# A change to a kernel

A Trainium2 kernel in raw Bass. Each change is traced through the code before it is run; then its result is given, and at the end why.

## The inputs

From the reference program:

~~~python
kernel_name = 'mk_decoder_preln_d1_seqx_r8_90b70a'
~~~

The reference program's inputs, by name, type and shape:

~~~text
x: float32 [8, 56, 128]
ctx_1024: float32 [8, 1500, 128]
L0_attn_W_kv: float32 [128, 32]
L0_attn_g_kv: float32 [32]
L0_attn_W_kdec: float32 [32, 128]
L0_attn_W_vdec: float32 [32, 128]
L0_attn_W_q: float32 [128, 64]
L0_attn_W_qdec: float32 [64, 128]
L0_attn_W_krope: float32 [128, 512]
L0_attn_W_qrope: float32 [64, 512]
L0_attn_W_o: float32 [128, 128]
L0_xattn_projection: float32 [32, 128]
L0_ffn_W_router: float32 [128, 8]
L0_ffn_W_up: float32 [8, 128, 512]
L0_ffn_W_down: float32 [8, 512, 128]
L0_ffn_W_sh_up: float32 [128, 512]
L0_ffn_W_sh_down: float32 [512, 128]
~~~

## The kernel

This version passes the check below. Parts that the changes do not touch are left out, as marked.

~~~python
from contextlib import ExitStack
import concourse.bass as bass
from concourse import mybir
import numpy as np
F32 = mybir.dt.float32
F32R = mybir.dt.float32r
U32 = mybir.dt.uint32
ALU = mybir.AluOpType
ACT = mybir.ActivationFunctionType
AX_X = mybir.AxisListType.X
B, T, D = 8, 56, 128
H, HD, RD = 16, 8, 32
KVR, QR = 32, 64
L, M = 1500, 32
E, HID = 8, 512
LN_EPS, RMS_EPS, XN_EPS, TOPK_EPS = 1e-5, 1e-6, 1e-6, 1e-6
SLOT = 64
PAIRS = B // 2
QK = HD + RD
HP = H // 2
VW = HD + 1
NT = B * T
GR = 4
CT = -(-L // 128)
GL = CT * 32
CW = D + 2
RING = 3
CHUNKS = HID // 128
NCH = (E + 1) * CHUNKS
PIECE = 6
# ... lines 31 to 41 stand in the diff
COL = {}
for _k, _n in W128.items():
    COL[_k] = (sum(v for v in list(W128.values())[:len(COL)]), _n)
N_X = W128["xpad"]
N_A = N_X + sum(W128[k] for k in ("ident", "wkv", "wq", "proj"))
N_W = sum(W128.values())
def decoder_layer(nc, pack128, wqcat, pack32, ctx_nat, ctx_tr, w_up, w_down, share, out):
    with ExitStack() as stack:
        def sb(name, shape, dt=F32):
            return stack.enter_context(nc.sbuf_tensor(name, shape, dt))
        def sem(name):
            return stack.enter_context(nc.semaphore(name))
        pk = sb("pk", [128, N_W])
        identr = sb("identr", [128, 128], F32R)
        maskr = sb("maskr", [128, T], F32R)
        wqc = sb("wqc", [2 * QR, H * QK // 2])
        wq2 = sb("wq2", [128, 2, QR])
        p32 = sb("p32", [KVR, 2 * H * HD + 1])
# ... lines 60 to 66 stand in the diff
        rstd = sb("rstd", [128, 3, PAIRS])
        mhalf = sb("mhalf", [128, PAIRS])
        y1 = sb("y1", [128, PAIRS, 128])
        yT = sb("yT", [128, PAIRS, 128])
        qcT = sb("qcT", [2 * QR, PAIRS, 128])
        kvss = sb("kvss", [128, PAIRS])
        kvms = sb("kvms", [128, PAIRS])
        kvrs = sb("kvrs", [128, PAIRS])
        kvnT = sb("kvnT", [KVR, PAIRS, 128])
        vv = sb("vv", [128, B, HP, 2 * VW])
# ... lines 77 to 83 left out
        pr = sb("pr", [128, HP, 2, SLOT])
# ... lines 85 to 96 left out
        hh, hl = sb("hh", [128, 4, NT], F32R), sb("hl", [128, 4, NT], F32R)
        den = sb("den", [128, 2])
        x2 = sb("x2", [128, PAIRS, 128])
# ... lines 100 to 107 left out
        sel = sb("sel", [128, 5, PAIRS, E])
        RA = stack.enter_context(nc.psum_tensor("RA", [128, 2, 512], F32))
        RB = stack.enter_context(nc.psum_tensor("RB", [128, 2, 512], F32))
        M0 = stack.enter_context(nc.psum_tensor("M0", [128, 512], F32))
        X0 = stack.enter_context(nc.psum_tensor("X0", [128, 512], F32))
        C0 = stack.enter_context(nc.psum_tensor("C0", [128, 512], F32))
        K0 = stack.enter_context(nc.psum_tensor("K0", [128, 512], F32))
        cb = craw[:, 0:E * NT].rearrange("p (e t) -> p e t", e=E)
        hf = craw[:, E * NT:(E + 4) * NT].rearrange("p (k t) -> p k t", k=4)
        rl = [a[:, :, :].rearrange("p h d -> p (h d)")[:, 0:NT] for a in rt]
        ot = qT[:, :, :].rearrange("p j t -> p (j t)")[:, 0:2 * NT].rearrange("p (k t) -> p k t", k=2)
# ... lines 119 to 125 stand in the diff
        ctxn = craw[:, RING * GR * GL:].rearrange("p (r d) -> p r d", r=RING)
        ctxtv = craw[:, 0:RING * GR * GL].rearrange("p (r g t) -> p r g t", r=RING, g=GR)
# ... lines 128 to 136 stand in the diff
            return n if n < AHEAD else n - AHEAD
        def span(n):
            return slice(0, DONE) if n < AHEAD else slice(DONE, NT) if piece(n) < AHEAD else slice(0, NT)
        def low_count(n):
# ... lines 141 to 146 stand in the diff
            a, n = COL[name]
            return pk[:, a:a + n]
# ... lines 149 to 163 stand in the diff
        def _(sp):
# ... lines 165 to 170 stand in the diff
                sp.dma_start(ctxtv[:, b % RING, :, :], ctx_tr[b]).then_inc(s_ct[b % RING], 16)
            def context_n(b):
                if b >= RING:
                    sp.wait_ge(S["ck"], b - RING + 1)
                sp.dma_start(ctxn[:, b % RING, :], ctx_nat[b]).then_inc(s_cn[b % RING], 16)
            def weights(k):
# ... lines 177 to 184 stand in the diff
            for b in range(1, B):
                context_t(b)
                context_n(b)
                for _ in range((0, 2, 0, 2, 1, 2, 1, 3)[b]):
                    weights(k)
                    k += 1
            assert k == 2 * NPC - 1
# ... lines 192 to 203 stand in the diff
            def slots(a, b):
                return a[:, b // 2, (b % 2) * SLOT:(b % 2) * SLOT + SLOT]
            def ctx_scores(b):
                pe.wait_ge(s_ct[b % RING], 16 * (b // RING + 1))
                if b >= 1:
                    pe.wait_ge(S["rf"], b)
                for g in range(GR):
                    mm = pe.matmul(C0[M * g:M * (g + 1), 0:GL], col("proj"), ctxtv[:, b % RING, g, :], start=True, stop=True)
                mm.then_inc(S["cs"], 1)
            def ctx_sums(b, half):
# ... lines 214 to 218 left out
                for j in range(half * CT // 2, (half + 1) * CT // 2):
                    g = j % GR
                    mm = pe.matmul(K0[M * g:M * (g + 1), 0:D + 1], rft[:, b % 2, j, :], tiles(b)[:, j, 0:D + 1],
                                   start=(j < GR), stop=(j >= CT - GR))
                if half == 1:
                    mm.then_inc(S["ck"], 1)
            def keep_warm(n):
                for _ in range(n):
                    pe.matmul(K0[:, 0:128], ident, ident, start=True, stop=True)
            def queries(p):
                if p >= 1:
                    pe.wait_ge(S["sub"], 2 * p)
                for g in range(2):
                    mm = pe.matmul(RA[:, g, 0:8 * QK], qcT[g * QR:(g + 1) * QR, p, :], wqc[g * QR:(g + 1) * QR, :], start=True, stop=True)
                mm.then_inc(S["pq"], 1)
            def key_heads(g):
                return RB[:, g, 0:8 * QK].rearrange("p (h d) -> p h d", h=8)
            def queries_turned(p):
                if p == 0:
                    pe.wait_ge(S["pads"], 2)
                pe.wait_ge(S["qadd"], p + 1)
                pe.wait_ge(S["rq"], 3 * (p + 1))
                for j in range(HP):
                    mm = pe.transpose(RA[:, j // 4, (j % 4) * 128:(j % 4 + 1) * 128],
                                      qtok[:, 2 * j:2 * j + 2, :].rearrange("p h d -> p (h d)"), ident)
                mm.then_inc(S["qtp"], 1)
            def rope_keys(p):
                if p >= 1:
                    pe.wait_ge(S["pT"], 2 * p)
                for g in range(2):
                    mm = pe.matmul(key_heads(g)[:, :, HD:QK], yT[:, p, :], col("krope")[:, g * 256:(g + 1) * 256], start=True, stop=True)
                return mm
            def content_keys(p):
                for g in range(2):
                    mm = pe.matmul(key_heads(g)[:, :, 0:HD], kvnT[:, p, :], p32[:, g * 64:(g + 1) * 64], start=True, stop=True)
                mm.then_inc(S["pk"], 1)
            def heads_turned(p):
                pe.wait_ge(S["atn"], p + 1)
                pe.transpose(M0[:, 144:272], at[:, :, :].rearrange("p h d -> p (h d)"), ident).then_inc(S["atp"], 1)
            def attn_out(p):
                pe.wait_ge(S["atT"], p + 1)
                pe.matmul(M0[:, 272:400], atT[:, :], col("wo"), start=True, stop=True).then_inc(S["wo"], 1)
            def y2_transpose(p):
# ... lines 262 to 264 left out
                pe.transpose(X0[:, 0:128], y2[:, :], ident).then_inc(S["y2tp"], 1)
            def query_features(p):
                pe.wait_ge(S["y2T"], p + 1)
                pe.wait_ge(S["pj"], 2)
                pe.matmul(X0[:, 128:256], proj4[:, :, :].rearrange("p g m -> p (g m)"), y2T[:, :], start=True, stop=True).then_inc(S["rfqp"], 1)
            def cross_out(p):
                pe.wait_ge(S["rfq"], p + 1)
                pe.wait_ge(S["kvs"], 2 * p + 2)
                for i in range(2):
                    mm = pe.matmul(X0[i * SLOT:(i + 1) * SLOT, 256:256 + D + 1], rfq[:, i * SLOT:(i + 1) * SLOT],
                                   kvs[:, 2 * p + i, :], start=True, stop=True)
                mm.then_inc(S["xo"], 1)
            def y3_transpose(p):
                pe.wait_ge(S["y3"], p + 1)
                pe.transpose(X0[:, 0:128], y3[:, :], ident).then_inc(S["y3tp"], 1)
            pe.wait_ge(S["pads"], 1)
            for _ in range(WARM):
                pe.matmul(K0[:, :], vv[:, 0:2, :, :].rearrange("p b j d -> p (b j d)")[:, 0:128],
                          vv[:, :, :, :].rearrange("p b j d -> p (b j d)")[:, 0:512], start=True, stop=True)
            def y1_transpose(p):
# ... lines 285 to 296 stand in the diff
            query_latents(0, 1).then_inc(S["qcp"], 1)
            pe.wait_ge(s_inB, 64)
            rope_keys(0).then_inc(S["pk"], 1)
            pe.wait_ge(S["qcT"], 1)
            queries(0)
            pe.wait_ge(S["kvcp"], 1)
            ctx_scores(0)
            pe.wait_ge(S["kvn"], 1)
            latents_turned(0).then_inc(S["kvtp"], 1)
            for p in range(1, PAIRS):
                mm = y1_transpose(p)
            mm.then_inc(S["yT"], 1)
            pe.wait_ge(S["kvnT"], 1)
            pe.wait_ge(S["rk"], 2)
            content_keys(0)
            pe.wait_ge(S["qc"], 2)
            for p in range(1, PAIRS):
                mm = pe.matmul(M0[:, p * KVR:(p + 1) * KVR], yT[:, p, :], col("wkv"), start=True, stop=True)
            mm.then_inc(S["kvtok"], 1)
            def values():
                pe.wait_ge(S["kvnT"], 2)
                wv = p32[:, H * HD:2 * H * HD].rearrange("p (j o d) -> p j o d", j=HP, o=2)
                for b in range(B):
                    for o in range(2):
                        mm = pe.matmul(M0[64 * o:64 * o + 64, b * 64:(b + 1) * 64], slots(kvnT, b), wv[:, :, o, :],
                                       start=True, stop=True)
                mm.then_inc(S["v"], 1)
            for p in range(PAIRS):
                if p == 0:
                    pe.wait_ge(S["rk"], 3)
                for j in range(HP):
                    if j % (HP // 2) == 0:
                        if p == 0:
                            pe.wait_ge(S["kadd0"], 1 + j // (HP // 2))
                        else:
                            pe.wait_ge(S["kadd"], 2 * p - 1 + j // (HP // 2))
                    mm = pe.transpose(RB[:, j // 4, (j % 4) * 128:(j % 4 + 1) * 128],
                                      ktok[:, 2 * j:2 * j + 2, :].rearrange("p h d -> p (h d)"), ident)
                    if j % (HP // 2) == HP // 2 - 1:
                        mm.then_inc(S["ktp"], 1)
# ... lines 337 to 343 left out
                if p == 0:
                    queries_turned(0)
                    query_latents(1, PAIRS).then_inc(S["qcp"], 1)
                if p >= 1:
                    pe.wait_ge(S["qT"], p + 1)
                else:
                    pe.wait_ge(S["qTv"], 1)
                    pe.wait_ge(S["idm"], 2)
                for o in range(2):
                    if p == 0 and o == 1:
                        pe.wait_ge(S["qT"], 1)
                    pe.matmul(RA[:, o, 0:HP * T], identr[:, :], maskr[:, :].unsqueeze(1).broadcast_to([128, HP, T]),
                              start=True, stop=False)
                for o in range(2):
                    r = slice(64 * o, 64 * o + SLOT)
                    for j in range(HP):
                        if o == 0 and j % (HP // 2) == 0:
                            pe.wait_ge(S["kT"], 2 * p + 1 + j // (HP // 2))
                        for i in range(2):
                            mm = pe.matmul(RA[i * SLOT:(i + 1) * SLOT, o, j * T:(j + 1) * T],
# ... lines 364 to 388 stand in the diff
                for j in range(HP):
                    mm = pe.transpose(RB[:, j // 4, (j % 4) * 128:(j % 4 + 1) * 128],
                                      pr[:, j, :, :].rearrange("p o t -> p (o t)"), ident)
# ... lines 392 to 397 stand in the diff
                if p == 0:
                    pe.wait_ge(S["vv"], 1)
                if p >= 1:
                    pe.wait_ge(S["x1"], p)
                for j in range(HP):
                    if j % (HP // 2) == 0:
                        pe.wait_ge(S["pT"], 2 * p + 1 + j // (HP // 2))
                    for i in range(2):
                        mm = pe.matmul(M0[i * SLOT:(i + 1) * SLOT, j * 2 * VW:(j + 1) * 2 * VW],
                                       pT[:, j, i * SLOT:(i + 1) * SLOT], vv[:, 2 * p + i, j, :], start=True, stop=True)
                mm.then_inc(S["pv"], 1)
# ... lines 409 to 422 left out
            def up_high(c, b0, b1):
                if c % PIECE == 0:
                    pe.wait_ge(S["wl"], c // PIECE + 1)
# ... lines 426 to 428 left out
            def up(c):
                if c >= UB:
                    pe.wait_ge(S["h"], nth(c - UB) + 1)
                up_high(c, 0, B)
                up_low(c, 0, B).then_inc(S["up"], 1)
            def router(p):
                return pe.matmul(M0[:, p * E:(p + 1) * E], y3T[:, p, :], col("router"), start=True, stop=True)
            def down(n):
                c, t = piece(n), span(n)
                e, j = divmod(c, CHUNKS)
                if j == 0 and e >= 2:
                    pe.wait_ge(S["acc0"], 1) if e == 2 else pe.wait_ge(S["ot"], e - 2)
                if c % PIECE == 0:
                    pe.wait_ge(S["wl"], NPC + c // PIECE + 1)
                pe.wait_ge(S["hh"], n + 1)
                bank = obank[e % 2][:, t]
                last = j == CHUNKS - 1
                product_high(bank, wdh[:, c, :], wdl[:, c, :], hh[:, c % 4, t], j == 0 and n != nth(0))
                wait_low(pe, n)
                mm = product_low(bank, wdh[:, c, :], hl[:, c % 4, t], last)
                if n >= AHEAD:
                    mm.then_inc(S["dn"], 1)
# ... lines 451 to 454 left out
            for c in range(4):
                mm = up_low(c, 0, done)
                if c < AHEAD:
                    mm.then_inc(S["up"], 1)
# ... lines 459 to 462 left out
            pe.wait_ge(S["kvs"], B)
            keep_warm(WARM_RFQ)
            cross_out(p)
            for n in range(AHEAD - 1):
                down(n)
            keep_warm(WARM_Y3)
            y3_transpose(p)
            down(AHEAD - 1)
            pe.wait_ge(S["y3T"], 2 * PAIRS)
            router(p).then_inc(S["lg"], 1)
            for c in range(4):
                up_high(c, done, B)
                if c == 0:
                    pe.wait_ge(S["y3l"], PAIRS)
# ... lines 477 to 487 stand in the diff
                    pe.wait_ge(S["cmb"], 1)
# ... lines 489 to 502 stand in the diff
                act.wait_ge(S[after], n)
                act.activation(dst, src, ACT.Copy, scale=scale).then_inc(S[done], 1)
            def flat(a):
                return a.rearrange("p a b -> p (a b)")
            def ctx_exp(b):
                act.wait_ge(S["cs"], b + 1)
                if b >= 1:
                    act.wait_ge(S["rft"], b)
                act.activation(rf[:, :], C0[:, 0:GL], ACT.Exp,
                               scale=float(D) ** -0.5).then_inc(S["rf"], 1)
            def ctx_kv(b):
# ... lines 514 to 522 stand in the diff
            def query_exp(p):
                act.wait_ge(S["rfqp"], p + 1)
# ... lines 525 to 537 stand in the diff
                if p >= 1:
                    act.wait_ge(S["sc"], 2 * p)
                copy(flat(qT[:, :, :]), flat(RA[:, :, :]), "qtp", p + 1, "qT")
            def half(dst, g, after, p, done):
                copy(flat(dst[:, g * HP // 2:(g + 1) * HP // 2, :]), RB[:, g, :], after, 2 * p + g + 1, done)
            def probabilities(p, o):
                if o == 0:
                    act.wait_ge(S["pads"], 2)
# ... lines 546 to 548 left out
                act.activation(pr[:, :, o, 0:T], sm[:, o, :, :], ACT.Exp, scale=float(QK) ** -0.5).then_inc(S["prb"], 1)
            for p in range(PAIRS):
                if p >= 1:
                    act.wait_ge(S["sc"], 2 * p)
                if p >= 1:
                    copy(atT[:, :], M0[:, 144:272], "atp", p, "atT")
                half(kT, 0, "ktp", p, "kT")
                half(kT, 1, "ktp", p, "kT")
# ... lines 557 to 565 stand in the diff
                probabilities(p, 0)
                if p >= 1:
# ... lines 568 to 574 stand in the diff
                    act.wait_ge(S["pv"], p)
                half(pT, 0, "ptp", p, "pT")
                half(pT, 1, "ptp", p, "pT")
                if p < PAIRS - 1:
                    ctx_exp(2 * p + 2)
                    turned_queries(p + 1)
                    ctx_kv(2 * p + 1)
                    weights_high(PPP * p + 2)
            def relu(n):
                c, t = piece(n), span(n)
                act.wait_ge(S["up"], n + 1)
                if n >= 2:
                    act.wait_ge(S["h"], n - 1)
                act.activation(rl[n % 2][:, t], ubank[c % UB][:, t], ACT.Relu).then_inc(S["rl"], 1)
            def hidden_high(n):
                c, t = piece(n), span(n)
                act.wait_ge(S["h"], n + 1)
                if c >= 4:
                    act.wait_ge(S["dn"], c - 3)
                act.activation(hh[:, c % 4, t], hf[:, c % 4, t], ACT.Copy).then_inc(S["hh"], 1)
# ... lines 595 to 601 left out
            hidden_high(0)
            query_exp(p)
            for n in range(2, AHEAD):
                relu(n)
                hidden_high(n - 1)
            hidden_high(AHEAD - 1)
            y3_copies(p)
            relu(nth(0))
            act.wait_ge(S["lg"], 1)
            act.activation(gate[:, 0, :, :], M0[:, 0:PAIRS * E].rearrange("p (q e) -> p q e", q=PAIRS), ACT.Exp,
# ... lines 612 to 623 stand in the diff
            pool.memset(vv[:, :, :, :], 0.0).then_inc(S["pads"], 1)
            pool.memset(qtok[:, :, QK:SLOT], 0.0)
            pool.memset(ktok[:, :, QK:SLOT], 0.0)
            pool.memset(pr[:, :, :, T:SLOT], 0.0).then_inc(S["pads"], 1)
            def power(dst, src, after, n, done):
                pool.wait_ge(S[after], n)
                pool.tensor_tensor(dst, src, mhalf[:, 0:src.shape[1]], ALU.pow).then_inc(S[done], 1)
            pool.wait_ge(S["pads"], 2)
            power(rstd[:, 0, 0:1], vpe[:, 0, 0:1], "ln_eps", 1, "ln_pow")
            pool.wait_ge(s_inA, 16)
            pool.tensor_copy(wq2[:, :, :], col("wq").unsqueeze(1).broadcast_to([128, 2, QR])).then_inc(S["pj"], 1)
            power(rstd[:, 0, 1:PAIRS], vpe[:, 0, 1:PAIRS], "ln_eps", 2, "ln_pow")
            power(kvrs[:, 0:1], kvms[:, 0:1], "kvms", 1, "kvpow")
            pool.wait_ge(S["ln_pow"], 2)
            pool.wait_ge(S["y1"], 1)
            for p in range(1, PAIRS):
                pool.tensor_scalar(y1[:, p, :], xin[:, p, :], mv[:, 0, p, 0:1], rstd[:, 0, p:p + 1],
                                   ALU.subtract, ALU.mult).then_inc(S["y1"], 1)
            for g in range(2):
                if g == 0:
                    pool.wait_ge(S["rk"], 2)
                heads_g = slice(g * H // 2, (g + 1) * H // 2)
                pool.tensor_tensor(ktok[:, heads_g, HD:QK], rt[0][:, heads_g, :], rt[1][:, heads_g, :],
                                   ALU.add).then_inc(S["kadd0"], 1)
            pool.tensor_copy(proj4[:, :, :], col("proj").unsqueeze(1).broadcast_to([128, GR, M])).then_inc(S["pj"], 1)
            power(kvrs[:, 1:PAIRS], kvms[:, 1:PAIRS], "kvms", 2, "kvpow")
            def low(dst, src, high, done):
                pool.tensor_tensor(dst, src, high.bitcast(F32), ALU.subtract).then_inc(S[done], 1)
# ... lines 652 to 659 stand in the diff
                if p >= 1:
                    ln_power(1, p - 1)
                if p < PAIRS - 1:
# ... lines 663 to 668 left out
            def hidden_low(n):
                c, t = piece(n), span(n)
                if not on_pool(c):
                    return
                pool.wait_ge(S["hh"], n + 1)
                if c >= 4:
                    pool.wait_ge(S["dn"], c - 3)
                low(hl[:, c % 4, t], hf[:, c % 4, t], hh[:, c % 4, t], "hlp")
            ln_power(1, PAIRS - 1)
            for n in range(AHEAD):
                hidden_low(n)
            ln_power(2, PAIRS - 1)
            def add_expert(e):
                pool.wait_ge(S["ot"], e)
                if e == 1:
                    pool.wait_ge(S["acc0"], 1)
                else:
                    pool.wait_ge(S["accp"], e - 1)
# ... lines 687 to 693 stand in the diff
                    weights_low(2 * NPC - LATE + LATE_AT.index(c))
        @block.vector
        def _(v):
            count = {}
            def step(ins, name):
                ins.then_inc(S[name], 1)
                count[name] = count.get(name, 0) + 1
            def own(name):
                v.wait_ge(S[name], count[name])
# ... lines 703 to 706 left out
            def low(dst, src, h):
                return v.tensor_tensor(dst, src, h.bitcast(F32), ALU.subtract)
            def features_turned(b):
                v.wait_ge(S["rf"], b + 1)
                if b >= 2:
                    v.wait_ge(S["ck"], b - 1)
                step(v.transpose(rft[:, b % 2, :, :].rearrange("p j m -> p (j m)"), rf[:, :]), "rft")
# ... lines 714 to 718 left out
            def ln_mean(k, p):
                own("ln_stat")
                step(v.bn_aggr(mv[:, k, p, :], stats[:, k, p, :]), "ln_mean")
            def ln_eps(k, p0, p1):
                own("ln_mean")
                step(v.tensor_scalar(vpe[:, k, p0:p1], mv[:, k, p0:p1, 1], LN_EPS, None, ALU.add), "ln_eps")
# ... lines 725 to 728 left out
                step(v.tensor_copy(t, src.rearrange("p (q d) -> p q d", d=KVR)), "kvcp")
                own("kvcp")
                step(v.tensor_tensor(q, t, t, ALU.mult), "kvsq")
                own("kvsq")
                step(v.tensor_reduce(kvss[:, p0:p1], q, AX_X, ALU.add), "kvss")
                own("kvss")
                step(v.tensor_scalar(kvms[:, p0:p1], kvss[:, p0:p1], 1.0 / KVR, RMS_EPS, ALU.mult, ALU.add), "kvms")
            def latents_normed(n, p0, p1):
                v.wait_ge(S["kvpow"], n)
                step(v.tensor_tensor(kvn[:, p0:p1, :], kvt[:, p0:p1, :], bcast(kvrs[:, p0:p1], [128, p1 - p0, KVR]), ALU.mult), "kvn")
# ... lines 739 to 744 left out
            v.wait_ge(S["ln_pow"], 1)
# ... lines 746 to 749 left out
            v.wait_ge(S["kvtok"], 1)
# ... lines 751 to 786 left out
            def norm2(p):
                v.wait_ge(S["ln_pow"], 2 * p + 3)
# ... lines 789 to 804 left out
            def norm3(p):
                v.wait_ge(S["ln_pow"], 2 * p + 4)
# ... lines 807 to 814 left out
            v.wait_ge(s_inB, 64)
# ... lines 816 to 819 left out
            latents_normed(1, 0, 1)
# ... lines 821 to 824 left out
            v.wait_ge(S["pads"], 2)
            v.wait_ge(S["pk"], 2)
            content(RB, ktok, "rk")
            content(RA, qtok, "rq")
# ... lines 829 to 841 stand in the diff
                    v.wait_ge(S["ktp"], 2 * p)
                    v.wait_ge(S["pk"], p + 2)
                    times_cos(RB)
                    if p >= 2:
                        norm3(p - 2)
                    times_sin(RB, 0, "rk")
                    attn_sums(p - 1)
                    times_sin(RB, 1, "rk")
# ... lines 850 to 862 stand in the diff
                    ln_mean(1, p - 1)
                    ln_eps(1, p - 1, p)
                if p >= 1:
                    v.wait_ge(S["prb"], 2 * p)
                wide = [128, HP, T]
                for o in range(2):
                    v.wait_ge(S["sc"], 2 * p + o + 1)
                    scores = RA[:, o, 0:HP * T].rearrange("p (j t) -> p j t", j=HP)
                    step(v.tensor_reduce(mx[:, o, :], scores, AX_X, ALU.max), "smx")
                    own("smx")
# ... lines 873 to 878 stand in the diff
                    v.wait_ge(S["qtp"], p + 1)
                    own("kadd") if p >= 1 else v.wait_ge(S["kadd0"], 2)
                    times_cos(RA)
# ... lines 882 to 896 left out
                    query_sum()
                if p >= 2:
                    y3_low(p - 2)
# ... lines 900 to 908 stand in the diff
                step(v.scalar_tensor_tensor(out=hf[:, c % 4, t], in0=ubank[c % UB][:, t], scalar=0.0, in1=rl[n % 2][:, t],
                                            op0=ALU.max, op1=ALU.mult), "h")
            def hidden_low(n):
                c, t = piece(n), span(n)
                if on_pool(c):
                    return
                v.wait_ge(S["hh"], n + 1)
                if c >= 4:
                    v.wait_ge(S["dn"], c - 3)
                step(low(hl[:, c % 4, t], hf[:, c % 4, t], hh[:, c % 4, t]), "hlv")
# ... lines 919 to 930 left out
            hidden_low(0)
# ... lines 932 to 935 left out
            ln_mean(2, p)
            ln_eps(2, p, p + 1)
            for n in range(2, AHEAD):
                hidden(n)
            norm3(p)
# ... lines 941 to 966 stand in the diff
                step(v.reciprocal(gate[:, 2, :, :], gate[:, 1, :, :]), "prbs")
            def choose_top():
                own("prbs")
                for p in range(PAIRS):
                    step(v.max(top[:, p, :], gate[:, 2, p, :]), "topv")
                own("topv")
                for p in range(PAIRS):
                    step(v.max_index(topi[:, p, :], top[:, p, :], gate[:, 2, p, :]), "topx")
            def choose_share():
                own("topx")
# ... lines 977 to 984 left out
                for k in range(2):
                    step(v.tensor_tensor(sel[:, k, :, :], iota, bcast(topf[:, :, k], shape), ALU.is_equal), "selc")
            def choose_weights():
                own("selc")
                for k in range(2):
                    step(v.tensor_tensor(sel[:, 2 + k, :, :], sel[:, k, :, :], bcast(top[:, :, k], shape), ALU.mult), "selc")
                own("selc")
                step(v.tensor_tensor(sel[:, 0, :, :], sel[:, 2, :, :], sel[:, 3, :, :], ALU.add), "selc")
                own("selc")
                own("drc")
# ... lines 995 to 1014 stand in the diff
    inv_freq = 1.0 / 10000.0 ** (np.arange(0, RD, 2, dtype=np.float32) / RD)
    freqs = np.outer(np.arange(T, dtype=np.float32), inv_freq)
    cos, sin = np.zeros((2, SLOT, RD), np.float32), np.zeros((2, SLOT, RD), np.float32)
    cos[:, :T] = np.cos(np.concatenate([freqs, freqs], -1))
    sin[:, :T] = np.sin(np.concatenate([-freqs, freqs], -1))
    return {
        "ident": np.eye(128, dtype=np.float32), "mask": mask.reshape(128, T), "cos": cos.reshape(128, RD),
        "sin": sin.reshape(128, RD), "iota": np.tile(np.arange(E, dtype=np.float32), (128, 1)),
    }
def kernel(x, ctx_1024, L0_attn_W_kv, L0_attn_g_kv, L0_attn_W_kdec, L0_attn_W_vdec, L0_attn_W_q, L0_attn_W_qdec,
# ... lines 1025 to 1037 left out
    wqcat = np.concatenate([a["L0_attn_W_qdec"].reshape(QR, H, HD), a["L0_attn_W_qrope"].reshape(QR, H, RD)], 2)
    pack32 = np.concatenate([a["L0_attn_W_kdec"], a["L0_attn_W_vdec"], a["L0_attn_g_kv"].reshape(KVR, 1)], 1)
# ... lines 1040 to 1044 left out
    up = np.concatenate([a["L0_ffn_W_sh_up"][None], a["L0_ffn_W_up"]], 0).reshape(E + 1, D, CHUNKS, 128)
    down = np.concatenate([a["L0_ffn_W_sh_down"][None], a["L0_ffn_W_down"]], 0).reshape(NCH, 128, D)
# ... lines 1047 to 1058 left out
~~~

## The check

Each version is built for the chip and then run in the instruction-level simulator with its race detector on. The run must end, and the outputs must be finite and agree with the reference within bounds. A version can fail by a data race, a semaphore race, a deadlock, NaN or inf, wrong values, a read of memory that it has not written, or a refusal by the build. The simulator fills memory that was never written with NaN and refuses most reads of bytes that still belong to an earlier tile.

## Change 1, to the kernel above

~~~diff
--- before.py
+++ after.py
@@ -31,11 +31,12 @@
 NPC = NCH // PIECE
 PPP = 2 * NPC // PAIRS
 AHEAD = 3
+NSP = NCH - CHUNKS
 DONE = (B - 2) * T
 LATE = 3
 LATE_AT = (3, 11, 19)
 WARM = 2
-WARM_KV, WARM_KT = 4, 2
+WARM_Y1, WARM_YT = 2, 3
 WARM_RFQ, WARM_Y3 = 2, 2
 NEG = -3.0e38
 W128 = dict(xpad=PAIRS * 128, ident=128, wkv=KVR, wq=QR, proj=M, krope=H * RD, wo=D, router=E, mask=T, cos=RD, sin=RD, iota=E)
@@ -60,7 +61,8 @@
         craw = sb("craw", [128, RING * (GR * GL + CT * CW)])
         wraw = sb("wraw", [128, 2, PIECE, 128])
         wuh, wul = sb("wuh", [128, NCH, 128], F32R), sb("wul", [128, NCH, 128], F32R)
-        wdh, wdl = sb("wdh", [128, NCH, 128], F32R), sb("wdl", [128, NCH, 128], F32R)
+        wdh, wdl = sb("wdh", [128, NSP, 128], F32R), sb("wdl", [128, NSP, 128], F32R)
+        wde = sb("wde", [128, CHUNKS, 128])
         stats = sb("stats", [128, 3, PAIRS, 6])
         mv = sb("mv", [128, 3, PAIRS, 2])
         vpe = sb("vpe", [128, 3, PAIRS])
@@ -119,7 +121,7 @@
         cT = kT[0:E, 0:4, :]
         acc = kT[:, 4:8, :].rearrange("p q (i t) -> p (q i) t", i=2)
         accv = acc[:, :, 0:T]
-        end = pr[:, 0:4, :, :].rearrange("p j o t -> p (j o) t")
+        he = craw[:, (E + 4) * NT:(E + 4) * NT + CHUNKS * B * SLOT].rearrange("p (k b t) -> p k b t", k=CHUNKS, b=B)
         fin = y1
         rt0q = [a[:, :, :].rearrange("p q (g d) -> p (q g) d", g=4) for a in (x2, y3T)]
         kvt, kvsq, kvn = (x1[:, k, :].rearrange("p (q d) -> p q d", q=PAIRS) for k in range(3))
@@ -128,9 +130,8 @@
         ubank = [RA[:, 0, :], RA[:, 1, :], RB[:, 0, :], RB[:, 1, :], M0[:, :]]
         UB = len(ubank)
         obank = [C0[:, :], K0[:, :]]
-        fbank = [a[:, 0:256].rearrange("p (q d) -> p q d", q=2) for a in (X0, M0)]
         def on_pool(c):
-            return c % 8 in (1, 3, 7) and c < NCH - 2
+            return c % 8 in (1, 3, 7) and c < NSP - 1
         def nth(c):
             return c + AHEAD
         def piece(n):
@@ -141,6 +142,12 @@
             return sum(on_pool(piece(k)) == on_pool(piece(n)) for k in range(n + 1))
         def wait_low(engine, n):
             engine.wait_ge(S["hlp"] if on_pool(piece(n)) else S["hlv"], low_count(n))
+        def pieces(k):
+            j = k % NPC
+            return slice(j * PIECE, min((j + 1) * PIECE, NCH if k < NPC else NSP))
+        def raw(k):
+            at_k = pieces(k)
+            return wraw[:, k % 2, 0:at_k.stop - at_k.start, :]
         def tiles(b):
             return ctxn[:, b % RING, :].rearrange("p (j d) -> p j d", j=CT)
         def col(name):
@@ -149,15 +156,15 @@
         ident = col("ident")
         xin = col("xpad").rearrange("p (q d) -> p q d", q=PAIRS)
         s_x, s_inA, s_inB, s_out = sem("s_x"), sem("s_inA"), sem("s_inB"), sem("s_out")
-        s_share = sem("s_share")
+        s_share, s_wde = sem("s_share"), sem("s_wde")
         s_cb = [sem("s_cb0"), sem("s_cb1")]
         s_cn = [sem(f"s_cn{i}") for i in range(RING)]
         s_ct = [sem(f"s_ct{i}") for i in range(RING)]
         s_w = [sem("s_w0"), sem("s_w1")]
-        names = """pads qcT qcp kadd0 qTv ln_stat ln_mean ln_eps ln_pow y1 yT qc kvtok kvcp kvsq kvss kvms kvpow kvn kvtp kvnT v vv
+        names = """pads ones qcT qcp kadd0 qTv ln_stat ln_mean ln_eps ln_pow y1 yT qc kvtok kvcp kvsq kvss kvms kvpow kvn kvtp kvnT v vv
             pq pk rq rk qadd kadd qtp ktp qT kT sc idm smx sub prb ptp pT pv rsum atn atp atT wo x1 y2 y2tp y2T
             pj rfqp rfq xo den drec x2 y3 y3tp y3T y3l cs rf rft ck kvs wh wl lg en one prbs topv topx topf dsum drc selc cmb
-            cmtp cT up rl h hh hlv hlp dn ot acc0 accp ftp fin""".split()
+            cmtp cT up rl h hh hlv hlp dn ot acc0 accp ftp base fin""".split()
         S = {n: sem("s_" + n) for n in names}
         block = stack.enter_context(nc.Block())
         @block.sync
@@ -165,6 +172,9 @@
             sp.dma_start(pk[:, 0:N_X], pack128[:, 0:N_X]).then_inc(s_x, 16)
             sp.dma_start(pk[:, N_X:N_A], pack128[:, N_X:N_A]).then_inc(s_inA, 16)
             sp.dma_start(pk[:, N_A:N_W], pack128[:, N_A:N_W]).then_inc(s_inB, 16)
+            for g in range(2):
+                sp.dma_start(wqc[g * QR:(g + 1) * QR, :], wqcat[:, g * 8 * QK:(g + 1) * 8 * QK]).then_inc(s_inB, 16)
+            sp.dma_start(p32[:, :], pack32).then_inc(s_inB, 16)
             def context_t(b):
                 if b >= RING:
                     sp.wait_ge(S["cs"], b - RING + 1)
@@ -177,8 +187,7 @@
                 if k >= 2:
                     sp.wait_ge(S["wl"], k - 1)
                 src = w_up if k < NPC else w_down
-                j = k % NPC
-                sp.dma_start(wraw[:, k % 2, :, :], src[:, j * PIECE:(j + 1) * PIECE, :]).then_inc(s_w[k % 2], 16)
+                sp.dma_start(raw(k), src[:, pieces(k), :]).then_inc(s_w[k % 2], 16)
             context_t(0)
             context_n(0)
             k = 0
@@ -192,12 +201,12 @@
             sp.wait_ge(S["cT"], 1)
             sp.dma_start(share, cT[:, :, :].rearrange("p q (i t) -> p (q i) t", i=2)[:, :, 0:T]).then_inc(s_share, 16)
             sp.wait_ge(s_share, 16)
-            for e in range(E):
+            for e in range(E - 1):
                 sp.dma_start(cb[:, e, :], share[e:e + 1, :, :].rearrange("e b t -> e (b t)").broadcast_to([128, NT])).then_inc(s_cb[e > 1], 16)
             weights(k)
-            for k in range(2):
-                sp.wait_ge(S["fin"], k + 1)
-                sp.dma_start(out[:, 2 * k:2 * k + 2, :], fin[:, 2 * k:2 * k + 2, :]).then_inc(s_out, 16)
+            sp.dma_start(wde[:, :, :], w_down[:, NSP:NCH, :]).then_inc(s_wde, 16)
+            sp.wait_ge(S["fin"], 2)
+            sp.dma_start(out[:, 0:2, :], fin[:, 0:2, :]).then_inc(s_out, 16)
             sp.wait_ge(s_out, 32)
         @block.tensor
         def _(pe):
@@ -285,12 +294,14 @@
                 pe.wait_ge(S["y1"], p + 1)
                 return pe.transpose(M0[:, p * 128:(p + 1) * 128], y1[:, p, :], ident)
             def latents_turned(p):
-                return pe.transpose(K0[0:KVR, p * 128:(p + 1) * 128], kvn[:, p, :], ident)
+                return pe.transpose(X0[0:KVR, p * 128:(p + 1) * 128], kvn[:, p, :], ident)
             def query_latents(p0, p1):
                 return pe.matmul(X0[:, p0 * 128:p1 * 128], wq2[:, :, :].rearrange("p g r -> p (g r)"),
                                  yT[:, p0:p1, :].rearrange("p q t -> p (q t)"), start=True, stop=True)
             pe.wait_ge(s_inA, 16)
+            keep_warm(WARM_Y1)
             y1_transpose(0).then_inc(S["yT"], 1)
+            keep_warm(WARM_YT)
             pe.wait_ge(S["qc"], 1)
             pe.matmul(C0[:, 0:KVR], yT[:, 0, :], col("wkv"), start=True, stop=True).then_inc(S["kvtok"], 1)
             pe.wait_ge(S["pj"], 1)
@@ -364,25 +375,26 @@
                                            qT[r, j, i * SLOT:(i + 1) * SLOT], kT[r, j, i * SLOT:i * SLOT + T],
                                            start=False, stop=(j == HP - 1))
                     mm.then_inc(S["sc"], 1)
-                    if p == 0 and o == 0:
-                        pe.wait_ge(S["kvn"], 2)
-                        for q in range(1, PAIRS):
-                            mm = latents_turned(q)
-                        mm.then_inc(S["kvtp"], 1)
-                        ctx_scores(1)
                     if o == 0 and p >= 1:
                         ctx_sums(2 * p, 0)
                 if p == 0:
-                    values()
                     ctx_sums(0, 0)
                 if p >= 1:
                     y2_transpose(p - 1)
                 ctx_sums(2 * p, 1)
+                if p == 0:
+                    ctx_scores(1)
+                    pe.wait_ge(S["kvn"], 2)
+                    for q in range(1, PAIRS):
+                        mm = latents_turned(q)
+                    mm.then_inc(S["kvtp"], 1)
+                    queries(1)
+                    values()
                 if p >= 1:
                     query_features(p - 1)
-                if p < PAIRS - 1:
-                    ctx_scores(2 * p + 2)
-                    queries(p + 1)
+                    if p < PAIRS - 1:
+                        ctx_scores(2 * p + 2)
+                        queries(p + 1)
                 if p >= 1:
                     cross_out(p - 1)
                 pe.wait_ge(S["prb"], 2 * (p + 1))
@@ -392,6 +404,8 @@
                     if j % (HP // 2) == HP // 2 - 1:
                         mm.then_inc(S["ptp"], 1)
                 ctx_sums(2 * p + 1, 0)
+                if p == 0:
+                    ctx_scores(2)
                 if p < PAIRS - 1:
                     rope_keys(p + 1)
                     content_keys(p + 1)
@@ -477,11 +491,26 @@
                 up_low(c, done, B).then_inc(S["up"], 1)
             pe.wait_ge(S["en"], 1)
             up(UB - 1)
-            def back(p, src, first=False, last=False):
-                return pe.matmul(fbank[p // 2][:, p % 2, :], src[:, 2 * p:2 * p + 2, :].rearrange("p b t -> p (b t)"), ident,
-                                 start=first, stop=last)
+            def down_last(c):
+                k = c - NSP
+                if k == 0:
+                    pe.wait_ge(S["ot"], E - 2)
+                    pe.wait_ge(s_wde, 16)
+                pe.wait_ge(S["h"], nth(c) + 1)
+                for p in range(PAIRS):
+                    mm = pe.matmul(obank[E % 2][:, p * 128:(p + 1) * 128],
+                                   he[:, k, 2 * p:2 * p + 2, :].rearrange("p b t -> p (b t)"), wde[:, k, :],
+                                   start=(k == 0 and p == 0), stop=(k == CHUNKS - 1 and p == PAIRS - 1))
+                mm.then_inc(S["dn"], 1)
+            def sums_turned():
+                pe.wait_ge(S["accp"], E - 1)
+                for p in range(PAIRS):
+                    mm = pe.transpose(X0[:, p * 128:(p + 1) * 128], acc[:, 2 * p:2 * p + 2, :].rearrange("p b t -> p (b t)"), ident)
+                mm.then_inc(S["ftp"], 1)
             for c in range(NCH):
-                down(nth(c))
+                if c == NCH - 1:
+                    sums_turned()
+                down(nth(c)) if c < NSP else down_last(c)
                 if c + UB < NCH:
                     up(c + UB)
                 if c == 3:
@@ -489,14 +518,6 @@
                     for p in range(PAIRS):
                         mm = pe.transpose(X0[0:E, p * 128:(p + 1) * 128], sel[:, 4, p, :], ident)
                     mm.then_inc(S["cmtp"], 1)
-            pe.wait_ge(S["accp"], E - 1)
-            for p in range(PAIRS):
-                back(p, acc, first=(p % 2 == 0))
-            for k in range(2):
-                pe.wait_ge(S["ot"], E + k)
-                for p in (2 * k, 2 * k + 1):
-                    mm = back(p, end, last=(p % 2 == 1))
-                mm.then_inc(S["ftp"], 1)
         @block.scalar
         def _(act):
             def copy(dst, src, after, n, done, scale=1.0):
@@ -514,9 +535,7 @@
                 copy(kvs[:, b, :], K0[:, 0:D + 1], "ck", b + 1, "kvs")
             def weights_high(k):
                 act.wait_ge(s_w[k % 2], 16 * (k // 2 + 1))
-                j = k % NPC
-                act.activation((wuh if k < NPC else wdh)[:, j * PIECE:(j + 1) * PIECE, :], wraw[:, k % 2, :, :],
-                               ACT.Copy).then_inc(S["wh"], 1)
+                act.activation((wuh if k < NPC else wdh)[:, pieces(k), :], raw(k), ACT.Copy).then_inc(S["wh"], 1)
             def y3_copies(p):
                 copy(y3T[:, p, :], X0[:, 0:128], "y3tp", p + 1, "y3T")
                 copy(y3h[:, p, :], X0[:, 0:128], "y3tp", p + 1, "y3T")
@@ -525,13 +544,10 @@
                 if p >= 1:
                     act.wait_ge(S["xo"], p)
                 act.activation(rfq[:, :], X0[:, 128:256], ACT.Exp, scale=float(D) ** -0.5).then_inc(S["rfq"], 1)
-            for g in range(2):
-                act.dma_start(wqc[g * QR:(g + 1) * QR, :], wqcat[:, g * 8 * QK:(g + 1) * 8 * QK]).then_inc(s_inB, 16)
-            act.dma_start(p32[:, :], pack32).then_inc(s_inB, 16)
             copy(yT[:, 0, :], M0[:, 0:128], "yT", 1, "qc")
             copy(qcT[:, 0, :], X0[:, 0:128], "qcp", 1, "qcT")
             act.wait_ge(s_inB, 64)
-            copy(kvnT[:, 0, :], K0[0:KVR, 0:128], "kvtp", 1, "kvnT", scale=p32[:, 256:257])
+            copy(kvnT[:, 0, :], X0[0:KVR, 0:128], "kvtp", 1, "kvnT", scale=p32[:, 256:257])
             copy(flat(yT[:, 1:PAIRS, :]), M0[:, 128:512], "yT", 2, "qc")
             ctx_exp(0)
             def turned_queries(p):
@@ -557,9 +573,9 @@
                 if p == 0:
                     copy(flat(qT[:, HP // 2:HP, :]), RA[:, 1, :], "qtp", 1, "qT")
                     copy(flat(qcT[:, 1:PAIRS, :]), X0[:, 128:512], "qcp", 2, "qcT")
-                    copy(flat(kvnT[:, 1:PAIRS, :]), K0[0:KVR, 128:512], "kvtp", 2, "kvnT", scale=p32[:, 256:257])
-                ctx_exp(2 * p + 1)
-                if p < PAIRS - 1:
+                else:
+                    ctx_exp(2 * p + 1)
+                if 1 <= p < PAIRS - 1:
                     weights_high(PPP * p)
                 if p >= 2:
                     y3_copies(p - 2)
@@ -568,7 +584,18 @@
                     copy(y2T[:, :], X0[:, 0:128], "y2tp", p, "y2T")
                     query_exp(p - 1)
                 ctx_kv(2 * p)
+                if p == 0:
+                    ctx_exp(1)
+                    copy(flat(kvnT[:, 1:PAIRS, :]), X0[0:KVR, 128:512], "kvtp", 2, "kvnT", scale=p32[:, 256:257])
                 probabilities(p, 1)
+                if p == 0:
+                    weights_high(0)
+                    act.wait_ge(S["v"], 1)
+                    act.wait_ge(S["ones"], 1)
+                    for o in range(2):
+                        src = M0[64 * o:64 * o + 64, :].rearrange("p (b j d) -> p b j d", b=B, j=HP)
+                        ins = act.activation(vv[64 * o:64 * o + 64, :, :, o * VW:o * VW + HD], src, ACT.Copy)
+                    ins.then_inc(S["vv"], 1)
                 if p < PAIRS - 1:
                     weights_high(PPP * p + 1)
                 if p >= 1:
@@ -612,12 +639,14 @@
                            scale=-1.0).then_inc(S["en"], 1)
             for c in range(1, NCH):
                 relu(nth(c))
-                hidden_high(nth(c - 1))
+                if c - 1 < NSP:
+                    hidden_high(nth(c - 1))
                 if c in LATE_AT:
                     weights_high(2 * NPC - LATE + LATE_AT.index(c))
                 if c == 6:
                     copy(flat(cT[:, :, :]), X0[0:E, :], "cmtp", 1, "cT")
-            hidden_high(nth(NCH - 1))
+            act.wait_ge(S["fin"], PAIRS)
+            act.dma_start(out[:, 2:4, :], fin[:, 2:4, :]).then_inc(s_out, 16)
         @block.gpsimd
         def _(pool):
             pool.memset(mhalf[:, :], -0.5)
@@ -652,8 +681,7 @@
             def weights_low(k):
                 pool.wait_ge(S["wh"], k + 1)
                 h, l = (wuh, wul) if k < NPC else (wdh, wdl)
-                j = k % NPC
-                low(l[:, j * PIECE:(j + 1) * PIECE, :], wraw[:, k % 2, :, :], h[:, j * PIECE:(j + 1) * PIECE, :], "wl")
+                low(l[:, pieces(k), :], raw(k), h[:, pieces(k), :], "wl")
             def ln_power(k, p):
                 power(rstd[:, k, p:p + 1], vpe[:, k, p:p + 1], "ln_eps", 2 * p + k + 2, "ln_pow")
             for p in range(PAIRS):
@@ -687,7 +715,8 @@
                 pool.tensor_tensor(accv, accv, ot[:, e % 2, :].rearrange("p (b t) -> p b t", b=B),
                                    ALU.add).then_inc(S["accp"], 1)
             for c in range(NCH):
-                hidden_low(nth(c))
+                if c < NSP:
+                    hidden_low(nth(c))
                 if c % CHUNKS == CHUNKS - 1 and c >= 3 * CHUNKS - 1:
                     add_expert(c // CHUNKS - 1)
                 if c in LATE_AT:
@@ -829,13 +858,13 @@
             query_sum(rt0q)
             step(high(identr[:, :], ident), "idm")
             step(high(maskr[:, :], col("mask")), "idm")
+            v.memset(vv[0:64, :, :, HD:HD + 1], 1.0)
+            v.memset(vv[64:128, :, :, VW + HD:VW + HD + 1], 1.0).then_inc(S["ones"], 1)
+            features_turned(0)
             v.wait_ge(S["qtp"], 1)
             step(v.tensor_copy(qT[:, 0:HP // 2, :].rearrange("p j t -> p (j t)"), RA[:, 0, :]), "qTv")
             v.wait_ge(S["kvtok"], 2)
             latents_squared(M0[:, KVR:PAIRS * KVR], 1, PAIRS)
-            latents_normed(2, 1, PAIRS)
-            v.memset(vv[0:64, :, :, HD:HD + 1], 1.0)
-            v.memset(vv[64:128, :, :, VW + HD:VW + HD + 1], 1.0)
             for p in range(PAIRS):
                 if p >= 1:
                     own("qadd")
@@ -850,13 +879,7 @@
                     attn_norm(p - 1)
                     content(RB, ktok, "rk")
                     key_sums()
-                features_turned(2 * p)
-                if p == 0:
-                    v.wait_ge(S["v"], 1)
-                    for o in range(2):
-                        src = M0[64 * o:64 * o + 64, :].rearrange("p (b j d) -> p b j d", b=B, j=HP)
-                        ins = v.tensor_copy(vv[64 * o:64 * o + 64, :, :, o * VW:o * VW + HD], src)
-                    step(ins, "vv")
+                    features_turned(2 * p)
                 if p >= 1:
                     residual1(p - 1)
                     stats1(p - 1)
@@ -873,6 +896,8 @@
                     step(v.tensor_tensor(sm[:, o, :, :], scores, bcast(mx[:, o, :], wide), ALU.subtract), "sub")
                     if o == 0 and p >= 1:
                         norm2(p - 1)
+                    if o == 0 and p == 0:
+                        latents_normed(2, 1, PAIRS)
                 features_turned(2 * p + 1)
                 if p < PAIRS - 1:
                     v.wait_ge(S["pq"], p + 2)
@@ -900,9 +925,15 @@
                 if p >= 1:
                     ln_mean(2, p - 1)
                     ln_eps(2, p - 1, p)
+            def tok(a):
+                return a.rearrange("p (b t) -> p b t", b=B)
             def hidden(n):
                 c, t = piece(n), span(n)
                 v.wait_ge(S["rl"], n + 1)
+                if c >= NSP:
+                    step(v.scalar_tensor_tensor(out=he[:, c - NSP, :, 0:T], in0=tok(ubank[c % UB][:, t]), scalar=0.0,
+                                                in1=tok(rl[n % 2][:, t]), op0=ALU.max, op1=ALU.mult), "h")
+                    return
                 if c >= 4:
                     v.wait_ge(S["hh"], nth(c - 4) + 1)
                     wait_low(v, nth(c - 4))
@@ -941,26 +972,19 @@
             for n in range(2, AHEAD):
                 hidden_low(n)
             y3_low(p)
-            def tok(a):
-                return a.rearrange("p (b t) -> p b t", b=B)
             def expert_out(e):
                 v.wait_ge(S["dn"], CHUNKS * (e + 1))
                 if e == 0:
                     step(v.tensor_copy(accv, tok(obank[0][:, 0:NT])), "acc0")
                     return
-                v.wait_ge(s_cb[e > 2], 16 * (2 if e <= 2 else E - 2))
-                if e == E:
-                    for k in range(2):
-                        b = slice(k * B // 2, (k + 1) * B // 2)
-                        step(v.tensor_tensor(end[:, b, 0:T], tok(obank[e % 2][:, 0:NT])[:, b, :], tok(cb[:, e - 1, :])[:, b, :],
-                                             ALU.mult), "ot")
-                    return
+                v.wait_ge(s_cb[e > 2], 16 * (2 if e <= 2 else E - 3))
                 if e >= 3:
                     v.wait_ge(S["accp"], e - 2)
                 step(v.tensor_tensor(ot[:, e % 2, :], obank[e % 2][:, 0:NT], cb[:, e - 1, :], ALU.mult), "ot")
             shape = [128, PAIRS, E]
             def choose_probs():
                 v.memset(acc[:, :, T:SLOT], 0.0)
+                v.memset(he[:, :, :, T:SLOT], 0.0)
                 v.wait_ge(S["en"], 1)
                 step(v.tensor_scalar(gate[:, 1, :, :], gate[:, 0, :, :], 1.0, None, ALU.add), "one")
                 own("one")
@@ -995,20 +1019,21 @@
                 step(v.tensor_tensor(sel[:, 4, :, :], sel[:, 0, :, :], bcast(tden[:, 2, :], shape), ALU.mult), "cmb")
             for c in range(NCH):
                 hidden(nth(c))
-                if c == NCH - 1:
-                    expert_out(c // CHUNKS - 1)
-                if c >= 1:
+                if c == NSP + 1:
+                    expert_out(E - 1)
+                if 1 <= c <= NSP:
                     hidden_low(nth(c - 1))
                 if 1 <= c <= 4:
                     (choose_probs, choose_top, choose_share, choose_weights)[c - 1]()
                 if c % CHUNKS == CHUNKS - 1 and CHUNKS < c < NCH - 1:
                     expert_out(c // CHUNKS - 1)
-            hidden_low(nth(NCH - 1))
-            expert_out(E)
-            for k in range(2):
-                v.wait_ge(S["ftp"], k + 1)
-                step(v.tensor_tensor(fin[:, 2 * k:2 * k + 2, :], fbank[k],
-                                     x2[:, 2 * k:2 * k + 2, :], ALU.add), "fin")
+            v.wait_ge(S["ftp"], 1)
+            step(v.tensor_tensor(x2[:, :, :], X0[:, :].rearrange("p (q d) -> p q d", q=PAIRS), x2[:, :, :], ALU.add), "base")
+            own("base")
+            v.wait_ge(S["dn"], NCH)
+            for p in range(PAIRS):
+                step(v.scalar_tensor_tensor(out=fin[:, p, :], in0=obank[E % 2][:, p * 128:(p + 1) * 128],
+                                            scalar=sel[:, 4, p, E - 1:E], in1=x2[:, p, :], op0=ALU.mult, op1=ALU.add), "fin")
 def _constants():
     mask = np.zeros((2, SLOT, T), np.float32)
     mask[:, :T] = np.where(np.tril(np.ones((T, T), bool)), 0.0, NEG)
~~~

### Trace

1. Hunks in order.
   - Constants: `NSP = 32`, new warm counts. `wdh`/`wdl` shrink to 32 chunks and `wde` is added.
   - `end` and `fbank` go; `he` overlays `craw`. `on_pool` is bounded by `NSP - 1`. `pieces` and `raw` slice the weights.
   - Semaphores `s_wde`, `ones`, `base` are added.
   - SP takes over the `wqc`/`p32` loads, issues 7 `cb` broadcasts, loads `wde`, and stores half of `out`.
   - PE: `latents_turned` moves from K0 to X0. In trip p=0, `ctx_scores(1)`, latents 1..3, `queries(1)` and `values()` move after `ctx_sums(0, 1)`. `ctx_scores(2)` moves later. `down_last` and `sums_turned` replace `back`.
   - ACT: `kvnT` is read from X0 and its second copy moves; the `vv` copy arrives; `out` 2:4 is stored.
   - Pool: pieces, and `hidden_low` only for c < 32.
   - DVE: `features_turned(0)`, the ones memsets and `latents_normed(2, ...)` move; `he` writes, `base` and a four-step `fin` are new.

2. Space and overlay. `wdh` and `wdl` lose 4·128·4 B each (4096 B) and `wde` adds 2048 B, so the total shrinks. `craw` holds 3·(1536+1560) = 9288 words. `he` spans 12·448 = 5376 to 5376+2048 = 7424, past `hf`, which ends at 5376. It covers old `ctxn` words. The `he` pad memset follows `hidden(nth(1))` on DVE, which waits `rl`, after `up`, after PE's `pe.wait_ge(S["kvs"], B)`; every context read is finished by then.

3. Weights. Up pieces are 6×6. Down pieces j=0..4 hold 6 chunks and j=5 holds 30..32, so `raw(11)` is 2 chunks wide, matching source and destination. The SP count is 11 before the late one, so the assert holds. `weights_high` still runs 0,1,2 in trip 0, then 3,4,5. SP's `weights(2)` waits `wl` 1, which follows ACT's `weights_high(0)`; nothing in trip 0 needs piece 2 before that. No cycle appears.

4. Tail counts.
   - `dn`: 32 from `down` plus 4 from `down_last` = 36, the value in `v.wait_ge(S["dn"], NCH)`.
   - `ot`: `expert_out(1..7)` gives 7. `down_last(32)` waits 6, which is `expert_out(6)` at DVE c=31, the last reader of C0. `expert_out(7)` at c=33 waits `dn` 32, after `hidden_low(nth(31))` at c=32.
   - `accp`: `add_expert(1..7)` gives 7, the wait in `sums_turned`.
   - `s_cb[1]`: e=2..6 gives 80 = 16·(E-3).
   - `on_pool(31)` is false under the new bound, and `wait_low` uses the same function.

5. Tail values. `he[:, k, 2p:2p+2, :]` as stationary gives tokens × D in C0, with four 128-column groups filling 512 fp32. Only k=0, p=0 carries `start`; by the Trainium skill's PSUM page that clears the whole bank's bits, so groups p=1..3 overwrite at k=0 and accumulate later. Each `fin` step has one PSUM tensor input and a `[128,1]` scalar `sel[:, 4, p, 7:8]`, the weight of expert 8. The pads of `he` are zero. `own("base")` covers the read of `x2`. `s_out` totals 32 from two queues with one final wait, so it is closed.

6. Early X0 use, first trip. `query_latents(0, 1)` writes X0[:,0:128]; ACT copies it and raises `qcT` to 1. PE waits `S["qcT"], 1` before `latents_turned(0)` writes X0[0:32,0:128]. ACT's `kvnT` copy follows `kvtp` 1, and PE waits `kvnT` 1 before `query_latents(1, PAIRS)`. This part is ordered.

7. X0, second use. `query_latents(1, PAIRS)` fills X0[:,128:512] and raises `qcp` to 2. ACT drains it with `copy(flat(qcT[:, 1:PAIRS, :]), X0[:, 128:512], "qcp", 2, "qcT")`. PE later issues `latents_turned(q)` for q=1..3 into X0[0:32, 128:512], the same bank, columns and quadrant. Which wait puts the drain before those transposes?
   - PE waits after `qcp`: `qTv` 1, `idm` 2, `qT` 1, `kT` 1 and 2, those of `ctx_sums(0, *)`, `s_ct[1]`, `rf` 1, `kvn` 2.
   - ACT's stream in trip 0 is `half(kT,0)`, `half(kT,1)`, the `qT` copy, then the `qcT` copy. `kT` 2 and `qT` 1 both fire on instructions before the drain; `rf` 1 is `ctx_exp(0)`, earlier still.
   - `kvn` 2 is DVE's `latents_normed(2, 1, PAIRS)`, which waits `kvpow` 2 and sits after `sc` 1. Pool's `kvpow` waits `kvms` 2, and before it `rk`, `y1` and `ln_pow`. None comes from ACT after the drain.
   - The start of `ctx_sums` is left out. For b=0 it plausibly waits on features and the context load; no printed line suggests a wait on `qcT` 2.

   No printed wait on `qcT` at 2 exists on PE.

8. Could a transitive path have supplied it? Before the change, ACT did the `qcT` copy, then the `kvnT` copy, and PE's `values()` began with `pe.wait_ge(S["kvnT"], 2)` ahead of `queries(1)`; that covered the read of `qcT`. Latents 1..3 went to K0, so X0 was untouched. Now `queries(1)` comes before `values()`, and `kvnT` 2 itself depends on `kvtp` 2, raised by the very transposes in question. So it cannot order them.

9. The same gap covers SBUF: `queries(1)` reads `qcT[:, 1, :]`. Its wait is `sub` 2, a DVE step resting on `sc` 2 and `smx`; DVE's chain to that point takes nothing from ACT after `qT`. ACT's write of `qcT[:,1:4]` and PE's read are also unordered. In practice the ACT copy likely ends much earlier, since PE runs 32 score matmuls and the context sums first. That is timing, not an ordering. The Trainium skill's overview says engines run in parallel and synchronize only through semaphores, and its PSUM page counts a TensorE write against a ScalarE read of one bank and quadrant as a collision.

10. Remaining places, briefly. `values()` overwrites M0 after `kvn` 2, which follows DVE's read of M0. ACT's `vv` copy waits `v` and `ones`, and PE waits `vv` before use. `ctx_scores(2)` waits `rf` 2, from `ctx_exp(1)`, which waits `cs` 2; no cycle. The two new `keep_warm` calls write K0 before any K0 reader. The `wqc`/`p32` loads still bring `s_inB` to 64.

11. Weighing. The tail rewrite, the counts, the space and the layout close. The open point is trip 0: X0[:,128:512] is rewritten by the latent transposes, and `qcT[:,1,:]` is read by `queries(1)`, with neither ordered after ACT's `qcT` copy. The X0 conflict is met first. The values would probably be right in simulated time, so the forecast is a report from the race detector. The residual doubt is the omitted head of `ctx_sums`.

Verdict before the run: it fails with a data race (chance of passing: 22 in 100).

### Result

The version failed with a data race.

~~~text
PsumBankConflict: PSUM bank conflict (core 0): PE WRITE(X0) and the earlier Activation READ(X0) both use PSUM bank 5, partitions 0-31, and nothing orders them: the earlier instruction is Activation instruction #9 and engine PE is only synchronized with Activation instructions through #8.
Prior Instruction I-1190 : ACT Activation wait:S[s_qcp]>=2 out=[dt.float32@qcT_set+128:[[512, 128], [1, 384]]] in=[dt.float32@X0_set+128:[[512, 128], [1, 384]], 0, 1, 0] func=ActivationFunctionType.Copy  update:S[s_qcT]++1
Current Instruction I-248 :  PE Matmult wait:S[s_kvn]>=2 out=[dt.float32@X0_set+128:[[512, 32], [1, 128]]] in=[dt.float32@pk_set+512:[[1544, 128], [1, 128]], dt.float32@x1_set+288:[[512, 128], [1, 32]]] start_tensor_calc=True stop_tensor_calc=True is_transpose=True tile_size=(128, 32) tile_position=(0, 0) 
~~~

## Trying a fix

Steps 7 to 9 found this fault: PE I-248, `latents_turned(q)`, waits `kvn` 2, while Activation #9 (I-1190) reads bank 5 and raises `qcT`. PE needs `qcT` at 2 before those transposes; placed there, it also orders the read in `queries(1)`.

~~~diff
--- before.py
+++ after.py
@@ -385,4 +385,5 @@
                 if p == 0:
                     ctx_scores(1)
+                    pe.wait_ge(S["qcT"], 2)
                     pe.wait_ge(S["kvn"], 2)
                     for q in range(1, PAIRS):
~~~

The second `qcT` increment comes from the copy that drains `X0[:, 128:512]`, so the wait covers both the bank and the SBUF tile. That copy needs `qcp` 2 and earlier ACT work, all fed by PE instructions before the new wait, so no cycle appears. Printed counts stay as traced. The risk left is a hidden second fault in trip 0 or the rewritten tail, where some lines are left out. Chance of passing: 83 in 100.

The patched version passed the check.

The pass confirms that the added wait orders the transposes in the checker; the patched version was not run on a chip. The patch cures the fault and keeps the whole change. The forecast's "all fed by PE instructions before the new wait" is not quite true: ACT also waits `act.wait_ge(s_inB, 64)`, which SP's loads raise.

## Why change 1 failed

The rule comes from the checker: two engines' accesses to one PSUM bank and partitions need an order. The Trainium skill's PSUM page says that a TensorE write overlapping a ScalarE read in one bank and quadrant raises an error and mostly spoils the read. Before the change, latents 1 to 3 used K0, and `pe.wait_ge(S["kvnT"], 2)` in `values()` ordered the `qcT` copy before `queries(1)`.

The trace in hindsight. The trace's forecast was right. Step 7 decided it, by listing PE's waits after `qcp` and finding none behind the `qcT` copy. It left the head of `ctx_sums` open; the result settles that nothing there ordered the copy. One slip changes nothing: step 1 says that `queries(1)` moves after `ctx_sums(0, 1)`, but it already followed it; it now comes before `values()` and `ctx_scores(2)`. Step 9's second gap, the read of `qcT[:, 1, :]`, is not named by the message; the printed lines support it, and the patched version closes it with the same wait, since `queries(1)` follows it on PE.

To carry over. When a PSUM bank and quadrant gets a new writer, or an instruction moves ahead of a wait that used to cover it, find the place of the earlier access in its engine's stream. If the two are on different engines, a wait on the later instruction's engine ahead of it, direct or through other engines, that rests on an increment raised by that access or by a later compute instruction or drain of the same engine as that access, orders them.
